# A change to a kernel

A Trainium2 kernel in raw Bass for eight cores. Each change is traced through the code before it is run; then its result is given, and at the end why.

## The inputs

From the reference program:

~~~python
kernel_name = 'mk_prb_d1_jaxref_4096_2d658f'
~~~

The reference program's inputs, by name, type and shape, before any split over the cores:

~~~text
L0_attn_x: float32 [1, 8192, 4096]
L0_attn_Wq: float32 [4096, 4096]
L0_attn_Wk: float32 [128, 4096]
L0_attn_Wv: float32 [128, 4096]
L0_attn_Wo: float32 [4096, 4096]
L0_ffn_gate_q: int32 [4096, 11008]
L0_ffn_gate_s: float32 [32, 11008]
L0_ffn_up_q: int32 [4096, 11008]
L0_ffn_up_s: float32 [32, 11008]
L0_ffn_down_q: int32 [11008, 4096]
L0_ffn_down_s: float32 [86, 4096]
~~~

## The kernel

This version passes the check below. Parts that the changes do not touch are left out, as marked.

~~~python
import contextlib
import math
import numpy as np
import ml_dtypes
import concourse.bass as bass
import concourse.mybir as mybir
from concourse.bass_utils import run_bass_kernel_spmd
F32 = mybir.dt.float32
BF16 = mybir.dt.bfloat16
I32 = mybir.dt.int32
I16 = mybir.dt.int16
AF = mybir.ActivationFunctionType
ALU = mybir.AluOpType
NCORE = 8
S = 8192
D = 4096
NH = 32
DH = 128
NJ = 32
TOWN = 1024
THALO = 1536
NIC = 86
NHS = 8
NTC = 8
# ... lines 25 to 37 stand in the diff
    rows = np.zeros((NIC, 128), np.int64)
    group = np.zeros((3, 128), np.int64)
# ... lines 40 to 43 left out
    for n, ic in enumerate(ORD):
# ... lines 45 to 56 left out
]
VW = 130
# ... lines 59 to 65 stand in the diff
H_Q = 4
H_O = H_Q + 2 * NH
H_G = H_O + 8 * NHS
H_D = H_G + 4 * NIC
NHALF = H_D + NPH * NHS
PTOFF = []
_c = 0
# ... lines 73 to 85 left out
def o_half(hs, q):
    return 15 * hs + q + 1
def o_bank(hs, tc):
    return 15 * hs + 8 + tc
def d_half(hs, q):
    return 29 * hs + q + 1
def d_bank(hs, tc):
    return 29 * hs + (22 if hs + 1 < NHS else 20) + tc
def d_parts(q):
    ks = list(range(4 * q, min(4 * q + 4, NIC)))
    return [(seg, [k - 4 * q for k in ks if SEG[k] == seg])
# ... lines 97 to 105 stand in the diff
def build_nc():
    nc = bass.Bass("TRN2", target_bir_lowering=False)
    def din(name, shape, dt):
        return nc.dram_tensor(name, shape, dt, kind="ExternalInput").ap()
    t_xs = din("xs", [12, 128, D], F32)
    t_wk = din("wkt", [128, D], F32)
    t_wv = din("wvt", [128, D], F32)
    t_wq = din("wqt", [NH, 128, D], F32)
    t_wo = din("wot", [NHS, 128, NJ * 512], F32)
# ... lines 115 to 128 stand in the diff
    A_XNT = A_WR + 32768
    A_R1 = A_XNT + 65536
# ... lines 131 to 145 stand in the diff
    blend = c1[:, 2 * TOWN:2 * TOWN + 32].bitcast(F32)
    ident = sb("ident_sb", [128, 128], BF16, o); o += 256
    krt = sb("krt", [128, THALO], BF16, o); o += 3072
    vaug = sb("vaug", [128, 12 * VW], BF16, o); o += 3136
    A_QR = o
# ... lines 151 to 164 left out
    A_PT = o
# ... lines 166 to 169 left out
    xnth = [sb("xnth0", [128, NJ * 256], BF16, p),
            sb("xnth1", [128, NJ * 256], BF16, A_R1)]
# ... lines 172 to 179 left out
    rstd = [sb(f"rstd{i}", [128, 1], F32, p + 32 * i) for i in range(2)]
    p += 64
# ... lines 182 to 205 stand in the diff
        def bank(i):
            return ps[:, i * 512:(i + 1) * 512]
        def bankbf(i):
            return bank(i).bitcast(BF16)
        def sem(name):
            return st.enter_context(nc.semaphore(name))
        x_in = [sem(f"x_in{i}") for i in range(NXS)]
        x_in_a = sem("x_in_a")
        c1_in, c2_in, ident_in = sem("c1_in"), sem("c2_in"), sem("ident_in")
        w_in = [sem(f"w_in{i}") for i in range(8)]
        su_in = [sem(f"su_in{i}") for i in range(2)]
        sd_in = [sem(f"sd_in{i}") for i in range(3)]
# ... lines 218 to 224 stand in the diff
        o_made, gu_made, d_made = sem("o_made"), sem("gu_made"), sem("d_made")
        eps_set, piece_stat, stat = sem("eps_set"), sem("piece_stat"), sem("stat")
        recip, shift = sem("recip"), sem("shift")
        copied_v, roped, ones_set = sem("copied_v"), sem("roped"), sem("ones_set")
        blended, dequanted = sem("blended"), sem("dequanted")
        y_made, o_added, d_added = sem("y_made"), sem("o_added"), sem("d_added")
# ... lines 231 to 236 stand in the diff
        for h in range(NH):
            halves += [(t_wq[h][:, c:c + 2048], 2048) for c in (0, 2048)]
# ... lines 239 to 247 stand in the diff
                halves.append((t_dq[hs][:, i0 * 512:i0 * 512 + n], n))
        def w_at(i):
# ... lines 250 to 262 stand in the diff
                dst = wr[i % 8][:, 0:n]
                if i >= H_G:
                    dst = dst.bitcast(I16)
                g.dma_start(dst, src).then_inc(w_in[i % 8], 16)
# ... lines 267 to 270 left out
            for half in range(2):
                g.wait_ge(q_made, 3 + half)
# ... lines 273 to 279 left out
            for i in range(14, H_O + 8):
                h, half = (i - 8 - H_Q) // 2, (i - 8 - H_Q) % 2
                g.wait_ge(q_made, 4 * h + 3 + half)
                load(i)
            for i in range(H_O + 8, H_G + 8):
# ... lines 285 to 293 stand in the diff
                g.wait_ge(d_made, d_half(hs, q) if q < NPH - 1
                          else d_bank(hs, 7))
                load(i)
        def sync_program(y):
# ... lines 298 to 307 left out
            def turn(h, b):
                c = h * TOWN + b * 256
                y.wait_ge(blended, 6 * (4 * h + b) + 6)
                y.dma_start_transpose(
                    at[:, c:c + 256].rearrange("p (q t) -> p q t", t=128),
# ... lines 313 to 365 stand in the diff
                    if i < NHALF:
                        hs2, q2 = (i - H_D) // NPH, (i - H_D) % NPH
                        for n, (seg, _) in enumerate(d_parts(q2)):
                            last = q2 == (10, 20, 21)[seg]
                            if last and hs2 + 1 < NHS:
                                y.wait_ge(dequanted,
# ... lines 372 to 382 stand in the diff
            def wait_copy(n, jb):
                if (n, jb) in XCD:
                    t.wait_ge(copied_v, XCD[(n, jb)])
                else:
                    t.wait_ge(copied_a, XCA[(n, jb)])
            def wait_tile(n):
                for jb in range(4):
                    wait_copy(n, jb)
            def wait_w(i):
                if i < H_G:
                    t.wait_ge(w_in[i % 8], w_at(i))
                else:
                    t.wait_ge(dequanted, DQ[i])
            def turn(n):
                for jb in range(4):
# ... lines 398 to 403 left out
                    if n:
                        wait_copy(n - 1, jb)
                    for k in range(8):
                        j = jb * 8 + k
                        ins = t.transpose(
                            bankbf(b)[:, k * 128:(k + 1) * 128],
                            xnb[n % NXS][:, j * 128:(j + 1) * 128],
# ... lines 411 to 417 stand in the diff
                    wait_w(2)
                    wait_w(3)
                if n in (4, 8):
                    t.wait_ge(v_copied, n // 4)
# ... lines 422 to 437 stand in the diff
            def q_part(h, g):
                ts, half = g // 2, g % 2
# ... lines 440 to 442 left out
                if half == 0 and h:
                    t.wait_ge(roped, 2 * rope_q(h - 1, 2 * ts + 1) + 1)
                for k in range(16):
# ... lines 446 to 452 stand in the diff
                if h == 0:
# ... lines 454 to 505 left out
            def wait_heads(n):
                for b in range(4):
                    t.wait_ge(at_in[b], 16 * n)
# ... lines 509 to 514 left out
            v_part(2)
# ... lines 516 to 524 stand in the diff
            v_part(5)
            q_part(0, 0)
            q_part(0, 1)
            turn(7)
# ... lines 529 to 536 stand in the diff
            turn(9)
            q_part(0, 3)
            v_part(8)
            q_part(1, 0)
# ... lines 541 to 555 stand in the diff
            q_part(1, 2)
# ... lines 557 to 586 left out
            def pass_half(i, ks, nk, lhs, tcs, inc_at):
                for tc in tcs:
                    for k in ks:
                        ins = t.matmul(
                            bank(tc), lhs(k, tc),
                            wr[i % 8][:, k % 4 * 512:k % 4 * 512 + 512],
                            start=(k == 0), stop=(k == nk - 1))
                    if tc in inc_at:
                        ins.then_inc(o_made if nk == NJ else d_made, 1)
# ... lines 596 to 606 left out
            for hs in range(1, NHS):
                for q in range(8):
                    i = H_O + hs * 8 + q
                    ks = range(4 * q, 4 * q + 4)
                    wait_w(i)
                    if q == 0:
                        for tc in every:
                            t.wait_ge(o_added, 8 * (hs - 1) + tc + 1)
                            pass_half(i, ks, NJ, at_lhs, (tc,), (7,))
# ... lines 616 to 683 stand in the diff
                                  every if q == NPH - 1 else (7,))
                if n_half < NPH:
                    wait_w(NHALF - 1)
                    wait_y(range(4 * n_half, NIC))
# ... lines 688 to 695 left out
        def vector_program(v):
            def bn_piece(n, c):
# ... lines 698 to 703 left out
                if c == 7:
                    ins.then_inc(piece_stat, 1)
# ... lines 706 to 708 left out
            def scale(n):
# ... lines 710 to 713 left out
                v.scalar_tensor_tensor(
# ... lines 715 to 726 stand in the diff
                n = src.shape[-1]
# ... lines 728 to 822 left out
            for i in range(4 * NH):
# ... lines 824 to 850 left out
                ins.then_inc(blended, 1)
                v.wait_ge(blended, 6 * i + 5)
                if i >= 2:
                    v.wait_ge(at_in[(i - 2) % 4], 16 * ((i - 2) // 4 + 1))
                for qi in range(2):
                    ins = v.scalar_tensor_tensor(
                        ac[p2][:, qi * 128:(qi + 1) * 128], part(qi, 2),
                        ww[p2][:, 2 * qi + 1:2 * qi + 2], ct[qi][:, :],
                        ALU.mult, ALU.add)
# ... lines 860 to 925 stand in the diff
                add_out(hs, d_made, d_bank, d_added, 32 * NHS)
        def scalar_program(s):
            s.dma_start(ident[:, :], t_ident).then_inc(ident_in, 16)
            def root(n):
                p = n % 2
                s.wait_ge(stat, n + 1)
                s.activation(sd[p][:, :], mv[p][:, 1:2], AF.Sqrt,
                             bias=epst[:, :], scale=1.0).then_inc(rooted, 1)
            def normal(n):
                w = D // 2 if n in (0, 11) else D
                s.wait_ge(shift, n + 1)
                for c in range(0, D, w):
                    if c:
                        s.wait_ge(normed, nrm_at(n, 0))
                    s.activation(
                        xnb[n % NXS][:, c:c + w], xst[n % NXS][:, c:c + w],
# ... lines 942 to 954 stand in the diff
                s.wait_ge(v_made, last_n + 1)
                s.activation(
# ... lines 957 to 959 left out
                    AF.Copy, bias=0.0, scale=1.0).then_inc(v_copied, 1)
            def sigmoid(h, g):
                s.wait_ge(scored, 4 * h + g + 1)
# ... lines 963 to 997 left out
            for i in range(4 * NH):
# ... lines 999 to 1007 left out
                ins.then_inc(weighed, 1)
            def store(dst, hs, added, base):
                for tc in range(NTC):
                    s.wait_ge(added, 8 * hs + tc + 1)
                    s.dma_start(dst[tc][:, hs * 512:(hs + 1) * 512],
                                xo[tc][:, :]).then_inc(xo_io[tc], 16)
            def load(src, hs, base):
                for tc in range(NTC):
                    s.wait_ge(xo_io[tc], base + 32 * hs)
# ... lines 1017 to 1050 stand in the diff
                    load(t_xa, hs + 1, 32 * NHS)
        with nc.Block() as blk:
# ... lines 1053 to 1080 left out
def kernel(L0_attn_x, L0_attn_Wq, L0_attn_Wk, L0_attn_Wv, L0_attn_Wo,
# ... lines 1082 to 1096 left out
    Wo = Wo[FEAT]
    rows, group = _hidden_rows()
# ... lines 1099 to 1110 stand in the diff
        Wq.reshape(NH, DH, NJ, 128).transpose(0, 3, 2, 1).reshape(NH, 128, D))
    wkt = np.ascontiguousarray(
# ... lines 1113 to 1163 left out
~~~

## The check

Each version is built for the chip and then run in the instruction-level simulator with its race detector on. The run must end, and the outputs must be finite and agree with the reference within bounds. A version can fail by a data race, a semaphore race, a deadlock, NaN or inf, wrong values, a read of memory that it has not written, or a refusal by the build. The simulator fills memory that was never written with NaN and refuses most reads of bytes that still belong to an earlier tile.

## Change 1, to the kernel above

~~~diff
--- before.py
+++ after.py
@@ -25,13 +25,14 @@
 SCALE = 1.0 / math.sqrt(DH)
 EPS = 1e-5
 BF16NP = ml_dtypes.bfloat16
-NYA = 32
-NYB = 32
-NYC = NIC - NYA - NYB
-_kept = iter(range(NYA + NYB))
-_streamed = iter(range(NYA + NYB, NIC))
-ORD = [next(_streamed) if n % 4 == 3 or n == NIC - 1 else next(_kept)
-       for n in range(NIC)]
+NPAIR = NIC // 2
+NU = 2 * NPAIR
+NKEPT = 64
+NYC = NIC - NKEPT
+SPOS = [18 + 3 * i for i in range(NYC)]
+_kept = iter(range(NKEPT))
+_streamed = iter(range(NKEPT, NIC))
+ORD = [next(_streamed) if n in SPOS else next(_kept) for n in range(NIC)]
 FEAT = (32 * np.arange(128)[None, :] + np.arange(NJ)[:, None]).reshape(-1)
 SEG = [0] * 42 + [1] * 42 + [2] * 2
 def _hidden_rows():
@@ -59,7 +60,7 @@
 XORD = [2, 3, 4, 5, 6, 7, 8, 9, 0, 1, 10, 11]
 NXS = 4
 NXO = 8
-NYT = 3
+NYT = 2
 NYR = 7
 NFK = 28
 NPH = (NIC + 3) // 4
@@ -97,9 +98,6 @@
             for seg in range(3) if any(SEG[k] == seg for k in ks)]
 DQ = {}
 _c = 0
-for _i in range(H_G, H_D):
-    _c += 1
-    DQ[_i] = _c
 for _i in range(H_D, NHALF):
     _c += len(d_parts((_i - H_D) % NPH))
     DQ[_i] = _c
@@ -115,14 +113,14 @@
     t_gq = din("gqt", [NIC, 128, D], I32)
     t_uq = din("uqt", [NIC, 128, D], I32)
     t_dq = din("dqt", [NHS, 128, NIC * 512], I32)
-    t_su = din("sut", [22, 128, 1024], F32)
+    t_su = din("sut", [NPAIR, 128, 512], F32)
     t_sdn = din("sdt", [NHS, 3, 128, 512], F32)
     t_c1 = din("c1", [128, 2 * TOWN + 32], BF16)
     t_c2 = din("c2", [128, 2 * 512 + 24], BF16)
     t_ident = din("ident", [128, 128], BF16)
     t_y = nc.dram_tensor("y", [NTC, 128, D], F32, kind="ExternalOutput").ap()
     t_xa = nc.dram_tensor("xa", [NTC, 128, D], F32, kind="Internal").ap()
-    t_ysp = nc.dram_tensor("ysp", [NIC - NYA, 128, TOWN], BF16,
+    t_ysp = nc.dram_tensor("ysp", [NPAIR, 128, 2 * TOWN], BF16,
                            kind="Internal").ap()
     BASE = 16512
     A_WR = BASE
@@ -131,15 +129,15 @@
     A_R2 = A_R1 + 65536
     def sb(name, shape, dt, off):
         return nc.alloc_sbuf_tensor_at(name, shape, dt, offset=off)
-    wr = [sb(f"wr{i}", [128, 2048], BF16, A_WR + 4096 * i) for i in range(8)]
+    ring = sb("wr", [128, 8 * 2048], BF16, A_WR)
+    wr = [ring[:, 2048 * i:2048 * (i + 1)] for i in range(8)]
     xnt = sb("xnt", [128, NJ * TOWN], BF16, A_XNT)
-    yb = sb("yb", [128, NYB * TOWN], BF16, A_XNT)
     xst = [sb(f"xst{i}", [128, D], F32, A_R1 + 16384 * i)
            for i in range(NXS)]
     xnb = [sb(f"xnb{i}", [128, D], BF16, A_R1 + 16384 * i)
            for i in range(NXS)]
     at = sb("at", [128, NH * TOWN], BF16, A_R1)
-    ya = sb("ya", [128, NYA * TOWN], BF16, A_R1)
+    fx = [sb(f"fx{i}", [128, 8192], BF16, A_R1 + 16384 * i) for i in range(3)]
     o = A_R2
     c1 = sb("c1_sb", [128, 2 * TOWN + 32], BF16, o); o += 4160
     cosq, sinq = c1[:, 0:TOWN], c1[:, TOWN:2 * TOWN]
@@ -182,24 +180,28 @@
     nmr = [sb(f"nmr{i}", [128, 1], F32, p + 32 * i) for i in range(2)]
     p += 64
     assert p <= A_PT + 24576
-    xo = [sb(f"xo{i}", [128, 512], F32,
-             A_PT + 2048 * i if i < 6 else A_QR + 2048 * (i - 6))
-          for i in range(NXO)]
-    su = [sb(f"su{i}", [128, 1024], F32, A_R2 + 4096 * i) for i in range(2)]
-    f = A_QR + 4096
-    sdn = [sb(f"sdn{i}", [128, 512], F32, f + 2048 * i) for i in range(3)]
-    f += 2048 * 3
-    assert A_R2 + 8192 + 2048 <= A_QR and f + 2048 <= A_PT
-    f2 = A_PT + 12288
-    sg = [sb(f"sg{i}", [128, TOWN], F32, f2 + 4096 * i) for i in range(2)]
-    f2 += 8192
-    yt = [sb(f"yt{i}", [128, TOWN], BF16,
-             f2 + 2048 * i if i < 2 else f) for i in range(NYT)]
-    assert f2 + 4096 <= A_PT + 24576
-    yc = [sb(f"yc{i}", [128, TOWN], BF16,
-             A_R2 + 8192 if i == 0 else
-             A_R2 + 2048 * (i - 1) if i < 5 else
-             A_PT + 12288 + 2048 * (i - 5)) for i in range(NYR)]
+    A_SUM = A_R2 + 4096
+    A_XO = A_SUM + 24576
+    A_SD = A_XO + 16384
+    assert A_SD + 2048 <= 229344
+    xo = [sb(f"xo{i}", [128, 512], F32, A_XO + 2048 * i) for i in range(NXO)]
+    su = [sb(f"su{i}", [128, 512], F32, A_R2 + 2048 * i) for i in range(2)]
+    w67 = [sb(f"w67_{i}", [128, 4096], BF16, A_SUM + 12288 * i)
+           for i in range(2)]
+    w1 = [sb(f"w1_{i}", [128, 2048], BF16, A_SUM + 12288 * i + 8192)
+          for i in range(2)]
+    sg = sb("sg", [128, 2 * TOWN], F32, A_XO)
+    yt = [sb(f"yt{i}", [128, 2 * TOWN], BF16, A_XO + 8192 + 4096 * i)
+          for i in range(NYT)]
+    snap = sb("snap", [128, 1536], F32, A_R1 + 49152)
+    cc = sb("cc", [128, 2 * TOWN], F32, A_R1 + 49152 + 6144)
+    sdn = [sb(f"sdn{i}", [128, 512], F32,
+              A_R2 + 2048 * (i - 1) if i else A_SD) for i in range(3)]
+    yk = [sb(f"yk{i}", [128, 8192], BF16, a) for i, a in enumerate(
+        (A_XNT + 32768, A_R1 + 16384, A_XNT, A_XNT + 49152, A_R1,
+         A_XNT + 16384, A_R1 + 32768, A_R1 + 49152))]
+    yc = [sb(f"yc{i}", [128, TOWN], BF16, A_SUM + 2048 * i)
+          for i in range(NYR)]
     st = contextlib.ExitStack()
     with st:
         ps = st.enter_context(nc.psum_tensor("ps", [128, 4096], F32))
@@ -218,7 +220,7 @@
         at_in = [sem(f"at_in{i}") for i in range(4)]
         xo_io = [sem(f"xo_io{i}") for i in range(NXO)]
         y_out = [sem(f"y_out{i}") for i in range(NYT)]
-        yb_in = [sem(f"yb_in{i}") for i in range(4)]
+        yk_in = [sem(f"yk_in{i}") for i in range(NKEPT // 4)]
         yc_in = [sem(f"yc_in{i}") for i in range(NYR)]
         turned, v_made, k_made = sem("turned"), sem("v_made"), sem("k_made")
         q_made, scored, av_made = sem("q_made"), sem("scored"), sem("av_made")
@@ -231,6 +233,8 @@
         rooted, normed, copied_a = sem("rooted"), sem("normed"), sem("copied_a")
         v_copied, sigmoided = sem("v_copied"), sem("sigmoided")
         weighed, siluted = sem("weighed"), sem("siluted")
+        formed, prepped = sem("formed"), sem("prepped")
+        snapped, joined = sem("snapped"), sem("joined")
         halves = []
         for src in (t_wk, t_wv):
             halves += [(src[:, c:c + 2048], 2048) for c in (0, 2048)]
@@ -239,9 +243,10 @@
         for hs in range(NHS):
             halves += [(t_wo[hs][:, c:c + 2048], 2048)
                        for c in range(0, NJ * 512, 2048)]
-        for ic in range(NIC):
-            for src in (t_gq, t_uq):
-                halves += [(src[ic][:, c:c + 2048], 2048) for c in (0, 2048)]
+        for u in range(NU):
+            for ic in (u // 2 * 2, u // 2 * 2 + 1):
+                halves += [((t_gq, t_uq)[u % 2][ic][:, c:c + 2048], 2048)
+                           for c in (0, 2048)]
         for hs in range(NHS):
             for i0 in range(0, NIC, 4):
                 n = 512 * min(4, NIC - i0)
@@ -250,13 +255,48 @@
             return 16 * (i // 8 + 1)
         def x_at(n):
             return 16 * (n // NXS + 1)
-        def x_place(n):
+        def xcol(j, t):
+            return ((j // 16 * 2 + t // 512) * 16 + j % 16) * 512 + t % 512
+        def x_tile(n, j):
             ti = XORD[n]
             if 2 <= ti < 10:
-                return xnt, TOWN, (ti - 2) * 128
-            return xnth[ti // 10], 256, (ti % 2) * 128
-        def y_spilled(ic):
-            return 16 * ((ic - NYA) // NYT + 1)
+                c = xcol(j, (ti - 2) * 128)
+                return xnt[:, c:c + 128]
+            c = j * 256 + ti % 2 * 128
+            return xnth[ti // 10][:, c:c + 128]
+        def x_dest(n, jb):
+            ti = XORD[n]
+            if 2 <= ti < 10:
+                c, w, t = xcol(jb * 8, (ti - 2) // 4 * 512), 512, (ti - 2) % 4
+                dst = xnt
+            else:
+                c, w, t, dst = jb * 8 * 256, 256, ti % 2, xnth[ti // 10]
+            return dst[:, c:c + 8 * w].rearrange("p (j t) -> p j t", t=w)[
+                :, :, t * 128:t * 128 + 128]
+        def x_block(i):
+            return xnt[:, 8192 * i:8192 * (i + 1)]
+        FORM = {1: fx[0][:, :], 2: fx[1][:, :], 3: x_block(0), 4: x_block(3),
+                5: x_block(2), 6: x_block(1), 7: fx[2][:, :]}
+        ORDER = (5, 2, 3, 4, 1, 6, 7)
+        BANK = {5: 0, 2: 1, 4: 2, 3: 3, 1: 4, 7: 5, 6: 6}
+        BLOCK = ((2, 1), (0, 3))
+        def unit(u):
+            return (H_G + 4 * u) % 8
+        def operand(u, m):
+            s = unit(u)
+            return {5: lambda: wr[s + 3], 2: lambda: wr[s],
+                    3: lambda: wr[s + 2], 4: lambda: wr[s + 1],
+                    1: lambda: w1[u % 2][:, :],
+                    6: lambda: w67[u % 2][:, 0:2048],
+                    7: lambda: w67[u % 2][:, 2048:4096]}[m]()
+        def gu_at(u, m):
+            return 7 * u + ORDER.index(m) + 1
+        def y_spilled(p):
+            return 16 * (p // NYT + 1)
+        def kept_place(k, tc):
+            ic = ORD[k]
+            c = (ic % 8 // 2 * 4 + BLOCK[ic % 2][tc // 4]) * 512 + tc % 4 * 128
+            return yk[ic // 8][:, c:c + 128]
         def gpsimd_program(g):
             def load(i):
                 src, n = halves[i]
@@ -285,9 +325,16 @@
                 hs, q = (i - 8 - H_O) // 8, (i - 8 - H_O) % 8
                 g.wait_ge(o_made, o_half(hs, q) if q < 7 else o_bank(hs, 7))
                 load(i)
-            for i in range(H_G + 8, H_D + 8):
-                m, half = (i - 8 - H_G) // 2, (i - 8 - H_G) % 2
-                g.wait_ge(gu_made, 3 * m + 2 + half)
+            for u in range(2, NU):
+                g.wait_ge(gu_made, gu_at(u - 2, 3))
+                load(H_G + 4 * u + 2)
+                load(H_G + 4 * u + 3)
+                g.wait_ge(gu_made, gu_at(u - 2, 4))
+                load(H_G + 4 * u)
+                load(H_G + 4 * u + 1)
+            for i in range(H_D, H_D + 8):
+                if i % 4 == 0:
+                    g.wait_ge(gu_made, gu_at(NU - 2 + (i - H_D) // 4, 4))
                 load(i)
             for i in range(H_D + 8, NHALF):
                 hs, q = (i - 8 - H_D) // NPH, (i - 8 - H_D) % NPH
@@ -313,53 +360,64 @@
                     ac[b % 2][:, :]).then_inc(at_in[b], 16)
             for i in range(4 * (NH - 1)):
                 turn(i // 4, i % 4)
-                if i == 4 * (NH - 1) - 2:
-                    y.wait_ge(av_made, 4 * (NH - 2) + 4)
-                    y.wait_ge(scored, 4 * (NH - 1) + 4)
-                    for tc in range(NTC):
-                        y.dma_start(xo[tc][:, :], t_xs[2 + tc][:, 0:512]
-                                    ).then_inc(xo_io[tc], 16)
             for b in range(4):
                 turn(NH - 1, b)
             y.wait_ge(av_made, 4 * NH)
             y.wait_ge(sigmoided, 4 * NH)
             for b in range(4):
                 y.wait_ge(at_in[b], 16 * NH)
+            for tc in range(NTC):
+                y.dma_start(xo[tc][:, :], t_xs[2 + tc][:, 0:512]
+                            ).then_inc(xo_io[tc], 16)
             y.wait_ge(o_made, o_bank(0, 7))
-            for g in range(2):
-                y.dma_start(su[g][:, :], t_su[g]).then_inc(su_in[g], 16)
-            for seg in range(3):
+            for p in range(2):
+                y.dma_start(su[p][:, :], t_su[p]).then_inc(su_in[p], 16)
+            y.dma_start(sdn[0][:, :], t_sdn[0, 0]).then_inc(sd_in[0], 16)
+            for tc in range(NTC):
+                y.wait_ge(o_added, 8 * (NHS - 1) + tc + 1)
+                y.dma_start(t_xa[tc][:, (NHS - 1) * 512:NHS * 512],
+                            xo[tc][:, :]).then_inc(xo_io[tc], 16)
+            def spill(p):
+                y.wait_ge(y_made, p + 1)
+                y.dma_start(t_ysp[p], yt[p % NYT][:, :]
+                            ).then_inc(y_out[p % NYT], 16)
+            def fetch(n):
+                ic = NKEPT + n % NYC
+                b0, b1 = sorted(BLOCK[ic % 2])
+                y.dma_start(
+                    yc[n % NYR][:, :].rearrange("p (a t) -> p a t", t=512),
+                    t_ysp[ic // 2].rearrange("p (a t) -> p a t", t=512)[
+                        :, b0:b1 + 1:b1 - b0, :]
+                ).then_inc(yc_in[n % NYR], 16)
+            def reload(m):
+                for e in range(2):
+                    p = 4 * m + 2 * e
+                    y.dma_start(
+                        yk[m][:, e * 4096:(e + 1) * 4096].rearrange(
+                            "p (a t) -> p a t", t=2 * TOWN),
+                        t_ysp[p:p + 2].rearrange("a p t -> p a t")
+                    ).then_inc(yk_in[2 * m + e], 16)
+            for p in range(NPAIR):
+                if p + 2 < NPAIR:
+                    y.wait_ge(prepped, 5 * (2 * p + 1) + 2)
+                    y.dma_start(su[p % 2][:, :], t_su[p + 2]
+                                ).then_inc(su_in[p % 2], 16)
+                if p:
+                    spill(p - 1)
+            y.wait_ge(prepped, 5 * (NU - 1) + 2)
+            for seg in (1, 2):
                 y.dma_start(sdn[seg][:, :], t_sdn[0, seg]
                             ).then_inc(sd_in[seg], 16)
-            def spill(ic):
-                y.wait_ge(y_made, 2 * ic + 2)
-                y.dma_start(t_ysp[ic - NYA], yt[ic % NYT][:, :]
-                            ).then_inc(y_out[ic % NYT], 16)
-            def fetch(n):
-                ic = NYA + NYB + n % NYC
-                y.wait_ge(y_out[ic % NYT], y_spilled(ic))
-                y.dma_start(yc[n % NYR][:, :], t_ysp[ic - NYA]
-                            ).then_inc(yc_in[n % NYR], 16)
-            for ic in range(NIC):
-                for which in range(2):
-                    for i in (H_G + 4 * ic + 2 * which + 4,
-                              H_G + 4 * ic + 2 * which + 5):
-                        g = (i - H_G) // 16 + 2
-                        if (i - H_G) % 16 == 15 and g < 22:
-                            y.wait_ge(dequanted, DQ[i])
-                            y.dma_start(su[g % 2][:, :], t_su[g]
-                                        ).then_inc(su_in[g % 2], 16)
-                    if which == 0 and ic > NYA:
-                        spill(ic - 1)
-                    if which == 0 and ic == NIC - 1:
-                        fetch(0)
-                        y.wait_ge(dequanted, DQ[H_D - 1])
-                        for n in range(1, 5):
-                            fetch(n)
-                        y.wait_ge(y_made, 2 * (NIC - 2) + 2)
-                        fetch(5)
-                        fetch(6)
-            spill(NIC - 1)
+            for p in (NPAIR - 3, NPAIR - 2):
+                y.wait_ge(y_out[p % NYT], y_spilled(p))
+            for m in range(7):
+                y.wait_ge(gu_made, gu_at(NU - 1, ORDER[m]))
+                reload(m)
+            spill(NPAIR - 1)
+            reload(7)
+            for n in range(NYR):
+                fetch(n)
+            y.wait_ge(y_out[(NPAIR - 1) % NYT], y_spilled(NPAIR - 1))
             for hs in range(NHS):
                 for q in range(NPH if hs + 1 < NHS else NPH - 3):
                     i = H_D + hs * NPH + q + 4
@@ -372,11 +430,14 @@
                                           DQ[i] - len(d_parts(q2)) + n + 1)
                                 y.dma_start(sdn[seg][:, :], t_sdn[hs2 + 1, seg]
                                             ).then_inc(sd_in[seg], 16)
-                    n = hs * NYC + q + NYR
-                    if n < NHS * NYC:
-                        y.wait_ge(d_made, d_half(hs, q) if q < NPH - 1
-                                  else d_bank(hs, 7))
-                        fetch(n)
+                    for k in range(4 * q, min(4 * q + 4, NIC)):
+                        if k not in SPOS:
+                            continue
+                        n = hs * NYC + SPOS.index(k) + NYR
+                        if n < NHS * NYC:
+                            y.wait_ge(d_made, d_half(hs, q) if q < NPH - 1
+                                      else d_bank(hs, 7))
+                            fetch(n)
             for tc in range(NTC):
                 y.wait_ge(xo_io[tc], 64 * NHS)
         def tensor_program(t):
@@ -411,7 +472,6 @@
                             ident[:, :])
                     ins.then_inc(turned, 1)
             def v_part(n, b=3):
-                src, w, c = x_place(n)
                 c0 = n % 4 % (4 if n < 8 else 2) * 128
                 wait_tile(n)
                 if n == 0:
@@ -422,16 +482,21 @@
                 for j in range(NJ):
                     ins = t.matmul(
                         bank(b)[:, c0:c0 + 128],
-                        src[:, j * w + c:j * w + c + 128],
+                        x_tile(n, j),
                         wr[2 + j // 16][:, j % 16 * 128:j % 16 * 128 + 128],
                         start=(j == 0), stop=(j == NJ - 1))
                 ins.then_inc(v_made, 1)
-            def k_half(src, w, c, n, half, b=2):
+            def own(ts):
+                return lambda j: xnt[:, xcol(j, ts * 512):
+                                     xcol(j, ts * 512) + 512]
+            def halo(side):
+                return lambda j: xnth[side][:, j * 256:j * 256 + 256]
+            def k_half(x, n, half, b=2):
                 for j in range(half * 16, half * 16 + 16):
                     ins = t.matmul(
                         bank(b)[:, 0:n],
                         wr[half][:, (j % 16) * 128:(j % 16 + 1) * 128],
-                        src[:, j * w + c:j * w + c + n],
+                        x(j),
                         start=(j == 0), stop=(j == NJ - 1))
                 if half == 1:
                     ins.then_inc(k_made, 1)
@@ -446,7 +511,7 @@
                     j = half * 16 + k
                     ins = t.matmul(
                         bank(ts)[:, :], wr[i % 8][:, k * 128:(k + 1) * 128],
-                        xnt[:, j * TOWN + ts * 512:j * TOWN + ts * 512 + 512],
+                        own(ts)(j),
                         start=(j == 0), stop=(j == NJ - 1))
                 ins.then_inc(q_made, 1)
             def scores(h, g):
@@ -516,9 +581,9 @@
             v_part(3)
             turn(4)
             wait_w(0)
-            k_half(xnt, TOWN, 0, 512, 0)
+            k_half(own(0), 512, 0)
             wait_w(1)
-            k_half(xnt, TOWN, 0, 512, 1)
+            k_half(own(0), 512, 1)
             turn(5)
             v_part(4)
             turn(6)
@@ -529,8 +594,8 @@
             v_part(6)
             wait_tile(7)
             t.wait_ge(roped, 2 * ROPE_K[0] + 1)
-            k_half(xnt, TOWN, 512, 512, 0)
-            k_half(xnt, TOWN, 512, 512, 1)
+            k_half(own(1), 512, 0)
+            k_half(own(1), 512, 1)
             turn(8)
             v_part(7)
             q_part(0, 2)
@@ -541,15 +606,15 @@
             turn(10)
             v_part(9)
             t.wait_ge(roped, 2 * ROPE_K[1] + 1)
-            k_half(xnth[0], 256, 0, 256, 0)
-            k_half(xnth[0], 256, 0, 256, 1)
+            k_half(halo(0), 256, 0)
+            k_half(halo(0), 256, 1)
             q_part(1, 1)
             turn(11)
             scores(0, 0)
             wait_tile(11)
-            k_half(xnth[1], 256, 0, 256, 0, 5)
+            k_half(halo(1), 256, 0, 5)
             scores(0, 1)
-            k_half(xnth[1], 256, 0, 256, 1, 5)
+            k_half(halo(1), 256, 1, 5)
             scores(0, 2)
             v_part(10, 6)
             v_part(11, 6)
@@ -616,68 +681,73 @@
                     else:
                         pass_half(i, ks, NJ, at_lhs, every,
                                   every if q == 7 else (7,))
-            for ic in range(NIC):
-                par = ic % 2
-                for which in range(2):
-                    i0 = H_G + ic * 4 + which * 2
-                    for ts in range(2):
-                        b = 4 * par + 2 * which + ts
-                        for half in range(2):
-                            i = i0 + half
-                            if ts == 0:
-                                wait_w(i)
-                            if half == 0:
-                                if ic < 2:
-                                    t.wait_ge(o_added, 8 * (NHS - 1) + b + 1)
-                                elif which == 0:
-                                    t.wait_ge(siluted, 2 * (ic - 2) + ts + 1)
-                                else:
-                                    t.wait_ge(y_made, 2 * (ic - 2) + ts + 1)
-                            for k in range(16):
-                                j = half * 16 + k
-                                ins = t.matmul(
-                                    bank(b),
-                                    wr[i % 8][:, k * 128:(k + 1) * 128],
-                                    xnt[:, j * TOWN + ts * 512:
-                                        j * TOWN + ts * 512 + 512],
-                                    start=(j == 0), stop=(j == NJ - 1))
-                            if ts == 1 or half == 1:
-                                ins.then_inc(gu_made, 1)
+            for u in range(NU):
+                for m in ORDER:
+                    if u == 0:
+                        t.wait_ge(o_added, 8 * (NHS - 1) + BANK[m] + 1)
+                    elif m == 5:
+                        t.wait_ge(snapped, 3 * u - 2)
+                    elif m == 2:
+                        t.wait_ge(snapped, 3 * u)
+                    elif m == 3:
+                        t.wait_ge(joined, 4 * u - 2)
+                    elif m == 1:
+                        t.wait_ge(joined, 4 * u - 1)
+                    elif m == 6:
+                        t.wait_ge(joined, 4 * u)
+                    if m == 5:
+                        t.wait_ge(prepped, 5 * u + 1)
+                        if u == 0:
+                            t.wait_ge(formed, 5)
+                    elif m == 2:
+                        t.wait_ge(prepped, 5 * u + 2)
+                    elif m == 3:
+                        t.wait_ge(prepped, 5 * u + 5)
+                    w, x = operand(u, m), FORM[m]
+                    for k in range(16):
+                        ins = t.matmul(
+                            bank(BANK[m]),
+                            w[:, k * 128:(k + 1) * 128],
+                            x[:, k * 512:(k + 1) * 512],
+                            start=(k == 0),
+                            stop=(k == 15))
+                    ins.then_inc(gu_made, 1)
             for hs in range(NHS):
                 def lhs(k, tc, hs=hs):
-                    ic = ORD[k]
-                    if ic < NYA:
-                        src, c = ya, ic * TOWN
-                    elif ic < NYA + NYB:
-                        src, c = yb, (ic - NYA) * TOWN
-                    else:
-                        n = hs * NYC + ic - NYA - NYB
-                        src, c = yc[n % NYR], 0
-                    return src[:, c + tc * 128:c + tc * 128 + 128]
+                    if k in SPOS:
+                        n = hs * NYC + SPOS.index(k)
+                        blocks = BLOCK[ORD[k] % 2]
+                        c = 512 * (blocks[tc // 4] > min(blocks))
+                        c += tc % 4 * 128
+                        return yc[n % NYR][:, c:c + 128]
+                    return kept_place(k, tc)
                 def wait_y(ks):
                     for k in ks:
-                        ic = ORD[k]
-                        if ic >= NYA + NYB:
-                            n = hs * NYC + ic - NYA - NYB
+                        if k in SPOS:
+                            n = hs * NYC + SPOS.index(k)
                             t.wait_ge(yc_in[n % NYR], 16 * (n // NYR + 1))
-                        elif ic >= NYA and hs == 0:
-                            t.wait_ge(yb_in[(ic - NYA) // 8], 16)
+                        elif hs == 0:
+                            t.wait_ge(yk_in[ORD[k] // 4], 16)
                 n_half = NPH if hs + 1 < NHS else NPH - 3
                 for q in range(n_half):
                     i = H_D + hs * NPH + q
                     ks = range(4 * q, min(4 * q + 4, NIC))
                     wait_w(i)
                     wait_y(ks)
-                    if q == 0:
+                    if hs == 0 and q == 0:
+                        t.wait_ge(snapped, 3 * NU)
+                        t.wait_ge(joined, 4 * NU - 2)
+                        pass_half(i, ks, NIC, lhs, range(4), ())
+                        wait_w(i + 1)
+                        wait_y(range(4, 8))
+                        pass_half(i + 1, range(4, 8), NIC, lhs, range(4), ())
+                        t.wait_ge(joined, 4 * NU)
+                        pass_half(i, ks, NIC, lhs, range(4, 8), (7,))
+                    elif hs == 0 and q == 1:
+                        pass_half(i, ks, NIC, lhs, range(4, 8), (7,))
+                    elif q == 0:
                         for tc in every:
-                            if hs:
-                                t.wait_ge(d_added, 8 * (hs - 1) + tc + 1)
-                            elif tc % 4 < 2:
-                                t.wait_ge(siluted, 2 * (NIC - 2 + tc // 4)
-                                          + tc % 2 + 1)
-                            else:
-                                t.wait_ge(y_made, 2 * (NIC - 2 + tc // 4)
-                                          + tc % 2 + 1)
+                            t.wait_ge(d_added, 8 * (hs - 1) + tc + 1)
                             pass_half(i, ks, NIC, lhs, (tc,), (7,))
                     else:
                         pass_half(i, ks, NIC, lhs, every,
@@ -715,12 +785,10 @@
                     nmr[p][:, :], mv[p][:, 0:1], -1.0, rstd[p][:, :],
                     ALU.mult, ALU.mult).then_inc(shift, 1)
             def x_copy(n, jb):
-                dst, w, off = x_place(n)
                 b = (5, 6, 7, 4)[jb]
                 v.wait_ge(turned, 4 * n + jb + 1)
                 v.tensor_copy(
-                    dst[:, :].rearrange("p (j t) -> p j t", t=w)[
-                        :, jb * 8:(jb + 1) * 8, off:off + 128],
+                    x_dest(n, jb),
                     bankbf(b).rearrange("p (j t) -> p j t", t=128)
                 ).then_inc(copied_v, 1)
             def rope_a(r, src, cos, sin):
@@ -860,66 +928,117 @@
                 ins.then_inc(blended, 1)
                 if hr < NH:
                     q_rope_b(hr, pr)
+            def form(m, x, y, op, after=None):
+                if after is not None:
+                    v.wait_ge(o_made, o_half(NHS - 1, after))
+                v.tensor_tensor(FORM[m], x, y, op).then_inc(formed, 1)
+            def times_scale(w, s):
+                m, c = w.shape[-1], s.shape[-1]
+                return v.scalar_tensor_tensor(
+                    w.rearrange("p (a c) -> p a c", c=c),
+                    w.bitcast(I16).rearrange("p (a c) -> p a c", c=c),
+                    -8.0, s.unsqueeze(1).broadcast_to([128, m // c, c]),
+                    ALU.add, ALU.mult)
+            def scale_tiles(u):
+                s, c = unit(u) * 2048, u % 2 * 256
+                scales = su[u // 2 % 2]
+                v.wait_ge(su_in[u // 2 % 2], 16 * (u // 4 + 1))
+                for half in (2, 3, 0, 1):
+                    i = H_G + 4 * u + half
+                    v.wait_ge(w_in[i % 8], w_at(i))
+                    if half == 3:
+                        times_scale(ring[:, s + 4096:s + 8192],
+                                    scales[:, c + 128:c + 256]
+                                    ).then_inc(prepped, 1)
+                    if half == 1:
+                        times_scale(ring[:, s:s + 4096],
+                                    scales[:, c:c + 128]
+                                    ).then_inc(prepped, 1)
+            def sum_tiles(u):
+                s = unit(u) * 2048
+                if u >= 2:
+                    v.wait_ge(gu_made, 7 * (u - 2) + 7)
+                v.wait_ge(prepped, 5 * u + 2)
+                v.tensor_tensor(w67[u % 2][:, :], ring[:, s:s + 4096],
+                                ring[:, s + 4096:s + 8192], ALU.add
+                                ).then_inc(prepped, 1)
+                v.tensor_tensor(w1[u % 2][:, :], ring[:, s:s + 2048],
+                                ring[:, s + 6144:s + 8192], ALU.add
+                                ).then_inc(prepped, 1)
+                inner = ring[:, s + 2048:s + 6144].rearrange(
+                    "p (a c) -> p a c", c=2048)
+                outer = ring[:, s:s + 8192].rearrange(
+                    "p (a c) -> p a c", c=2048)[:, 0:4:3, :]
+                v.wait_ge(prepped, 5 * u + 3)
+                v.tensor_tensor(inner, inner, outer, ALU.subtract
+                                ).then_inc(prepped, 1)
+            mid, ends = cc[:, 0:TOWN], cc[:, TOWN:2 * TOWN]
+            def join_mid(u):
+                v.wait_ge(snapped, 3 * u + 3)
+                v.wait_ge(gu_made, max(gu_at(u, 3), gu_at(u, 4)))
+                if u % 2:
+                    v.wait_ge(siluted, u // 2)
+                elif u:
+                    v.wait_ge(y_made, u // 2)
+                v.tensor_tensor(mid, ps[:, 1024:2048], snap[:, 0:1024],
+                                ALU.add).then_inc(joined, 1)
+                v.tensor_tensor(ends, ps[:, 1024:2048], snap[:, 512:1536],
+                                ALU.subtract).then_inc(joined, 1)
+            def join_ends(u):
+                p = u // 2
+                two = ends.rearrange("p (a c) -> p a c", c=512)
+                v.wait_ge(gu_made, gu_at(u, 1))
+                v.wait_ge(joined, 4 * u + 2)
+                v.tensor_tensor(
+                    two, bank(BANK[1]).unsqueeze(1).broadcast_to(
+                        [128, 2, 512]), two, ALU.add).then_inc(joined, 1)
+                v.wait_ge(gu_made, 7 * u + 7)
+                v.wait_ge(joined, 4 * u + 3)
+                v.tensor_tensor(ends, ps[:, 2560:3584], ends, ALU.add
+                                ).then_inc(joined, 1)
+                if u % 2:
+                    v.wait_ge(siluted, p + 1)
+                    if p >= NYT:
+                        v.wait_ge(y_out[p % NYT], y_spilled(p - NYT))
+                    v.wait_ge(joined, 4 * u + 4)
+                    v.tensor_tensor(yt[p % NYT][:, :], sg[:, :], cc[:, :],
+                                    ALU.mult).then_inc(y_made, 1)
             def dequant(i):
                 if i >= NHALF:
                     return
-                n = halves[i][1]
                 v.wait_ge(w_in[i % 8], w_at(i))
-                if i < H_D:
-                    ic, which = (i - H_G) // 4, (i - H_G) // 2 % 2
-                    g, c = ic // 4, which * 512 + ic % 4 * 128
-                    v.wait_ge(su_in[g % 2], 16 * (g // 2 + 1))
-                    todo = [(wr[i % 8][:, 0:n], su[g % 2][:, c:c + 128])]
-                else:
-                    hs, q = (i - H_D) // NPH, (i - H_D) % NPH
-                    todo = []
-                    for seg, a in d_parts(q):
-                        v.wait_ge(sd_in[seg], 16 * (hs + 1))
-                        todo.append((wr[i % 8][:, a[0] * 512:
-                                               (a[-1] + 1) * 512],
-                                     sdn[seg][:, :]))
-                for w, s in todo:
-                    m, c = w.shape[-1], s.shape[-1]
-                    v.scalar_tensor_tensor(
-                        w.rearrange("p (a c) -> p a c", c=c),
-                        w.bitcast(I16).rearrange("p (a c) -> p a c", c=c),
-                        -8.0, s.unsqueeze(1).broadcast_to([128, m // c, c]),
-                        ALU.add, ALU.mult).then_inc(dequanted, 1)
+                hs, q = (i - H_D) // NPH, (i - H_D) % NPH
+                for seg, a in d_parts(q):
+                    v.wait_ge(sd_in[seg], 16 * (hs + 1))
+                    times_scale(wr[i % 8][:, a[0] * 512:(a[-1] + 1) * 512],
+                                sdn[seg][:, :]).then_inc(dequanted, 1)
             def add_out(hs, made, made_at, added, base):
                 for tc in range(NTC):
                     v.wait_ge(xo_io[tc], base + 32 * hs + 16)
                     v.wait_ge(made, made_at(hs, tc))
                     v.tensor_tensor(xo[tc][:, :], bank(tc), xo[tc][:, :],
                                     ALU.add).then_inc(added, 1)
+            a11, a21, a12, a22 = (x_block(i) for i in range(4))
             for hs in range(NHS):
                 if hs == NHS - 1:
-                    for i in range(H_G, H_G + 4):
+                    form(1, a11, a22, ALU.add, 1)
+                    form(2, a21, a22, ALU.add, 3)
+                    form(6, a21, a11, ALU.subtract)
+                    scale_tiles(0)
+                    sum_tiles(0)
+                    form(7, a12, a22, ALU.subtract, 5)
+                    form(5, a11, a12, ALU.add)
+                add_out(hs, o_made, o_bank, o_added, 0)
+            for u in range(NU):
+                if u + 1 < NU:
+                    scale_tiles(u + 1)
+                else:
+                    for i in range(H_D, H_D + 4):
                         dequant(i)
-                add_out(hs, o_made, o_bank, o_added, 0)
-            for ic in range(NIC):
-                par = ic % 2
-                for which in range(2):
-                    i0 = H_G + ic * 4 + which * 2
-                    dequant(i0 + 4)
-                    if i0 + 5 < H_D + 4:
-                        dequant(i0 + 5)
-                    if which == 0:
-                        continue
-                    for ts in range(2):
-                        v.wait_ge(siluted, 2 * ic + ts + 1)
-                        v.wait_ge(gu_made, 3 * (2 * ic + 1) + 1 + 2 * ts)
-                        if ic < NYA:
-                            dst = ya[:, ic * TOWN + ts * 512:
-                                     ic * TOWN + ts * 512 + 512]
-                        else:
-                            dst = yt[ic % NYT][:, ts * 512:ts * 512 + 512]
-                            if ic - NYT >= NYA:
-                                v.wait_ge(y_out[ic % NYT],
-                                          y_spilled(ic - NYT))
-                        v.tensor_tensor(
-                            dst, sg[par][:, ts * 512:(ts + 1) * 512],
-                            bank(4 * par + 2 + ts), ALU.mult
-                        ).then_inc(y_made, 1)
+                join_mid(u)
+                if u + 1 < NU:
+                    sum_tiles(u + 1)
+                join_ends(u)
             for hs in range(NHS):
                 for q in range(NPH if hs + 1 < NHS else NPH - 3):
                     dequant(H_D + hs * NPH + q + 4)
@@ -942,13 +1061,11 @@
                         AF.Identity, bias=nmr[n % 2][:, :],
                         scale=rstd[n % 2][:, :]).then_inc(normed, 1)
             def x_copy(n, *jbs):
-                dst, w, off = x_place(n)
                 for jb in jbs:
                     b = (5, 6, 7, 4)[jb]
                     s.wait_ge(turned, 4 * n + jb + 1)
                     s.activation(
-                        dst[:, :].rearrange("p (j t) -> p j t", t=w)[
-                            :, jb * 8:(jb + 1) * 8, off:off + 128],
+                        x_dest(n, jb),
                         bankbf(b).rearrange("p (j t) -> p j t", t=128),
                         AF.Copy, bias=0.0, scale=1.0).then_inc(copied_a, 1)
             def v_copy(last_n, n, kc, b=3):
@@ -1017,34 +1134,34 @@
                     s.dma_start(xo[tc][:, :],
                                 src[tc][:, hs * 512:(hs + 1) * 512]
                                 ).then_inc(xo_io[tc], 16)
-            for hs in range(NHS):
+            for hs in range(NHS - 1):
                 store(t_xa, hs, o_added, 0)
-                if hs + 1 < NHS:
-                    load(t_xs[2:10], hs + 1, 0)
-            for b in range(4):
-                s.wait_ge(at_in[b], 16 * NH)
-            for ic in range(NIC):
-                par = ic % 2
-                for ts in range(2):
-                    s.wait_ge(gu_made, 3 * (2 * ic) + 1 + 2 * ts)
-                    if ic >= 2:
-                        s.wait_ge(y_made, 2 * (ic - 2) + ts + 1)
-                    s.activation(
-                        sg[par][:, ts * 512:(ts + 1) * 512],
-                        bank(4 * par + ts), AF.Silu, bias=0.0, scale=1.0
-                    ).then_inc(siluted, 1)
-            for tc in range(NTC):
-                s.wait_ge(xo_io[tc], 32 * NHS)
+                load(t_xs[2:10], hs + 1, 0)
+            def keep(u, m, *cols):
+                s.wait_ge(gu_made, gu_at(u, m))
+                for c in cols:
+                    s.activation(snap[:, c:c + 512], bank(BANK[m]),
+                                 AF.Identity, bias=0.0, scale=1.0
+                                 ).then_inc(snapped, 1)
+            for u in range(NU):
+                p = u // 2
+                if u:
+                    s.wait_ge(joined, 4 * u - 2)
+                keep(u, 5, 512)
+                keep(u, 2, 0, 1024)
+                if u % 2:
+                    if p == 0:
+                        for tc in range(NTC):
+                            s.wait_ge(xo_io[tc], 32 * NHS)
+                    s.wait_ge(joined, 4 * u)
+                    if p:
+                        s.wait_ge(y_made, p)
+                    s.activation(sg[:, :], cc[:, :], AF.Silu, bias=0.0,
+                                 scale=1.0).then_inc(siluted, 1)
+            s.wait_ge(y_made, NPAIR)
+            for p in (NPAIR - 2, NPAIR - 1):
+                s.wait_ge(y_out[p % NYT], y_spilled(p))
             load(t_xa, 0, 32 * NHS)
-            s.wait_ge(gu_made, 6 * NIC)
-            for q in range(4):
-                for ic in range(NYA + 8 * q + 5, NYA + 8 * q + 8):
-                    s.wait_ge(y_out[ic % NYT], y_spilled(ic))
-                s.dma_start(
-                    yb[:, q * 8 * TOWN:(q + 1) * 8 * TOWN].rearrange(
-                        "p (a t) -> p a t", t=TOWN),
-                    t_ysp[8 * q:8 * q + 8].rearrange("a p t -> p a t")
-                ).then_inc(yb_in[q], 16)
             for hs in range(NHS):
                 store(t_y, hs, d_added, 32 * NHS)
                 if hs + 1 < NHS:
@@ -1099,12 +1216,11 @@
     hid = rows.reshape(-1)
     gate_q, up_q = gate_q[FEAT][:, hid], up_q[FEAT][:, hid]
     down_q = down_q[hid][:, FEAT]
-    sut = np.zeros((22, 128, 2, 4, 128), np.float32)
+    sut = np.zeros((NPAIR, 128, 2, 2, 128), np.float32)
     for which, s in enumerate((gate_s, up_s)):
-        s = np.repeat(s[:, hid], 4, axis=0).reshape(128, NIC, 128)
-        for ic in range(NIC):
-            sut[ic // 4, :, which, ic % 4] = s[:, ic]
-    sut = sut.reshape(22, 128, 1024)
+        s = np.repeat(s[:, hid], 4, axis=0).reshape(128, NPAIR, 2, 128)
+        sut[:, :, which] = s.transpose(1, 0, 2, 3)
+    sut = sut.reshape(NPAIR, 128, 512)
     sdt = np.ascontiguousarray(
         down_s[:, FEAT][group].reshape(3, 128, NHS, 512).transpose(2, 0, 1, 3))
     wqt = np.ascontiguousarray(
~~~

### Trace

1. The diff, hunk by hunk.
 - Constants: `NYA/NYB` become `NPAIR=43`, `NU=86`, `NKEPT=64`, `NYC=22`, `SPOS=18,21,...,81`; `NYT` becomes 2; `DQ` covers only the down halves.
 - DRAM: `sut` is [43,128,512]; `ysp` is per pair, 2048 columns.
 - SBUF: one `ring` with views `wr`; `fx`, `w67`, `w1`, `sg`, `yt`, `snap`, `cc`, `yk`, `yc` and new places for `xo`, `su`, `sdn`.
 - Semaphores: `yk_in`, `formed`, `prepped`, `snapped`, `joined`.
 - `halves` are ordered by unit; `xcol` blocks `xnt` into four 8192-column blocks; `FORM`, `ORDER`, `BANK`, `BLOCK` are added.
 - gpsimd: loads paced by `gu_at`.
 - sync: xo loads moved later; spill, reload, fetch by pair.
 - tensor: V, K and Q read through `xcol`; the gate/up loop does seven products per unit; the down lhs and waits are new.
 - vector: `form`, `scale_tiles`, `sum_tiles`, `join_mid`, `join_ends`.
 - scalar: `keep`, one Silu per pair, the reload of `xo`.
 - host: `sut` by pair.

2. Do the seven products combine correctly? Unit weights are W0=(ic0,K0), W1=(ic0,K1), W2=(ic1,K0), W3=(ic1,K1). `xcol` gives blocks a11=(T0,K0), a21=(T1,K0), a12=(T0,K1), a22=(T1,K1). The operands are M5=(a11+a12)W3, M2=(a21+a22)W0, M3=a11(W2-W3), M4=a22(W1-W0), M1=(a11+a22)(W0+W3), M6=(a21-a11)(W0+W2), M7=(a12-a22)(W1+W3). `snap` holds M2, M5, M2; banks 2 and 3 hold M4 and M3. So `mid` is M4+M2 and M3+M5; `ends` becomes M4-M5+M1+M7 and M3-M2+M1+M6. These are the four quadrants of the product.

3. Where do they lie in `cc`? Block 0 is M4+M2 = a21·W0+a22·W1 = (ic0,T1). Block 1 is a11·W2+a12·W3 = (ic1,T0). Blocks 2 and 3 are (ic0,T0) and (ic1,T1). `BLOCK = ((2, 1), (0, 3))` is indexed by `[ic % 2][tc // 4]`, so an even tile with `tc >= 4` takes block 1, which is (ic1,T0), although (ic0,T1) lies in block 0. Both `kept_place` and the `yc` lhs use this. It puts wrong, finite values into the down pass on any schedule, but shows only in the final comparison.

4. Weight slots. `prepped` grows by 5 per unit: two scalings, `w67`, `w1`, `inner`. M5 waits 5u+1, M2 waits 5u+2, M3 waits 5u+5, so M4, M1, M6 and M7 follow the sums. The `inner` write touches slots s+1 and s+2, which M5 and M2 do not read. Loads for u+2 into s+2, s+3 wait for M3 of u, and into s, s+1 for M4; the Trainium skill's TensorE page says matmuls complete in program order, so M5 and M2 are covered. `w67` reuse waits `7*(u-2)+7`. Closed.

5. PSUM. For u≥1 M5 waits snapped 3u-2, M2 waits 3u, M3 joined 4u-2, M1 4u-1, M6 4u. For u=1: 1, 3, 2, 3, 4, respectively the M5 copy, both M2 copies, both mid joins, the M1 join and the M6/M7 join of unit 0. For u=85 the same offsets hold. Each join has one tensor input in PSUM, as the Trainium skill's PSUM page demands. `snap` reuse waits joined 4u-2, the completion of `join_mid(u-1)`. The banks are guarded.

6. The O pass and the formed blocks. `fx[0]` covers heads 0–7 and waits for q=1; `fx[1]` covers heads 8–15 and waits for q=3; `fx[2]` covers heads 16–23 and waits for q=5. In-place blocks 1 and 2 are written by operations issued after the others that read a21 and a12, with no wait between. M5 of unit 0 waits `formed` 5. `sg` overlays xo 0–3, and the first Silu waits `xo_io` 32*NHS. Likely no hole there.

7. Is `cc` protected when gate results give way to up results? Gate unit u=2p fills `cc`; up unit u=2p+1 overwrites it. Silu on scalar comes in the odd unit: `keep(u, 5, 512)`, `keep(u, 2, 0, 1024)`, then `s.wait_ge(joined, 4 * u)`, then `s.activation(sg[:, :], cc[:, :], AF.Silu ...).then_inc(siluted, 1)`. For pair p it raises `siluted` to p+1.

8. The overwriting side is `join_mid(u)`: `v.wait_ge(snapped, 3 * u + 3)`, `v.wait_ge(gu_made, max(gu_at(u, 3), gu_at(u, 4)))`, and for odd u `v.wait_ge(siluted, u // 2)`. With u=1 the wait is `siluted >= 0`, which holds at the start. With u=3 it is `siluted >= 1`, met by the Silu of pair 0, while the bytes in `cc` belong to pair 1, whose Silu makes 2. With u=85 it is 42, while pair 42's Silu makes 43.

9. Does another wait order that Silu before `join_mid(u)`? `snapped >= 3u+3` comes from the copies issued before the Silu on the scalar queue, so it says nothing of the Silu. `gu_made` for M3 and M4 depends on `joined 4u-2`, `prepped` and earlier products, none of which follows this Silu. The even-unit wait `y_made, u // 2` covers pair p-1 only. `join_ends` waits `siluted, p + 1`, but after both writes of `join_mid`.

10. So the vector write of `mid = cc[:, 0:TOWN]` and then of `ends` has no order against the scalar read `cc[:, :]`. This occurs in all 43 pairs. The Trainium skill's architecture overview states that engines run in parallel and meet only through semaphores.

11. Progress: gate unit 0 joins need products of unit 0 and snaps; the Silu needs joined 4u from the preceding unit; nothing waits in a circle. Nothing in these lines stops the run before the first Silu. Spill waits `y_made`, and `yt` reuse waits `y_out` of p-2; both close.

12. Two faults are found: an unordered read and write of `cc`, first met in unit 1, and a block map that exchanges two quadrants, seen only when outputs are compared. The first is exposed on any schedule to the race detector and comes earlier. The forecast is a data race on `cc` between Silu and `join_mid`.

Verdict before the run: it fails with a data race (chance of passing: 3 in 100).

### Result

The version failed with a data race.

~~~text
RaceCondition: Single-core race (core 0)
WRITE(cc_114) without proper synchronization with prior op READ(cc_114) which is Activation instruction #572, but this WRITE is only synchronized with Activation instructions through #571.
Prior Instruction I-33666 : ACT Activation out=[dt.float32@sg_110_set:[[2048, 128], [1, 2048]]] in=[dt.float32@cc_114_set:[[2048, 128], [1, 2048]], 0, 1, 0] func=ActivationFunctionType.Silu  update:S[siluted]++1
Current Instruction I-29688 : DVE TensorTensor out=[dt.float32@cc_114_set:[[2048, 128], [1, 1024]]] in=[dt.float32@ps_set+1024:[[4096, 128], [1, 1024]], dt.float32@snap_113_set:[[1536, 128], [1, 1024]]] op=AluOpType.add  update:S[joined]++1
~~~

## Trying a fix

Step 8 found it: Activation #572 is the Silu reading `cc`, I-29688 the `mid` addition in odd-unit `join_mid`; synchronization reaches only #571. Its `siluted` wait needs one more. Step 3's separate `BLOCK` fault also needs mending, to (2, 0) and (1, 3).

~~~diff
--- before.py
+++ after.py
@@ -280,5 +280,5 @@
         ORDER = (5, 2, 3, 4, 1, 6, 7)
         BANK = {5: 0, 2: 1, 4: 2, 3: 3, 1: 4, 7: 5, 6: 6}
-        BLOCK = ((2, 1), (0, 3))
+        BLOCK = ((2, 0), (1, 3))
         def unit(u):
             return (H_G + 4 * u) % 8
@@ -978,5 +978,5 @@
                 v.wait_ge(gu_made, max(gu_at(u, 3), gu_at(u, 4)))
                 if u % 2:
-                    v.wait_ge(siluted, u // 2)
+                    v.wait_ge(siluted, u // 2 + 1)
                 elif u:
                     v.wait_ge(y_made, u // 2)
~~~

Odd unit u now waits for the Silu of its own pair before either write of `cc`. That Silu needs only joins of u-1, copies of M5 and M2, and the earlier product, so no circle forms. The new map matches all four quadrants, and the `fetch` slices 0:3:2 and 1:4:2 are valid. The remaining risks are rounding in the seven-product form and a later overlay race. Chance of passing: 82 in 100.

The patched version passed the check.

The run confirms that the two hunks together pass and that no circle forms; neither was run alone, and the patched version was not run on a chip. The patch cures both faults. It gives up the overlap of a pair's Silu with the odd unit's mid joins, and with the vector work queued behind them, such as `sum_tiles(u + 1)`. The forecast's "needs only" is too narrow: for pair 0 the Silu also follows `s.wait_ge(xo_io[tc], 32 * NHS)`. The later `v.wait_ge(siluted, p + 1)` is now redundant but harmless.

## Why change 1 failed

A buffer may be overwritten only when the write is ordered after every read, by another engine, of what it now holds. The message reports that the `mid` write is ordered only after Activation #571, while the Silu that reads `cc` is #572. The Trainium skill's architecture overview says that engines run in parallel and meet only through semaphores. Before the change, gate results stayed in PSUM banks of their own, refilled only after `siluted`. On a chip the add could replace gate values that Silu is still reading, so harm is possible there too (not run).

The trace in hindsight. The forecast was right, by the real cause. Steps 8 and 9 decided it: the wait value 0 at u = 1, and the finding that neither `snapped` nor `gu_made` follows the Silu. Step 3's quadrant fault is real by the code; the failing run stopped at the race and did not show it, and no run had the old map with the race mended. The patched version mends both and passed.

Step 5's counts hold: at u = 1, `snapped` 3 does mean both M2 copies. Step 6's head ranges for `fx` rest partly on left-out lines of the O pass; the patched version keeps the same forms and waits, and it passed.

To carry over. When one buffer is reused for two successive results, check that the first overwrite is ordered after every reader of the result now in it. Where a wait on the reader's own semaphore is to give that order, its count must include that reader, and the wait must stand before the overwrite.
